# A change to a kernel

A Trainium2 kernel in raw Bass for eight cores. Each change is traced through the code before it is run; then its result is given, and at the end why.

## The inputs

From the reference program:

~~~python
kernel_name = 'mk_sandwich_d1_jaxref_1024_9f6f2f'
~~~

The reference program's inputs, by name, type and shape, before any split over the cores:

~~~text
L0_attn_x: float32 [8, 2048, 1024]
L0_attn_ln1_w: float32 [1024]
L0_attn_ln1_b: float32 [1024]
L0_attn_Wqk: float32 [256, 1024]
L0_attn_bqk: float32 [256]
L0_attn_Wv: float32 [2048, 1024]
L0_attn_bv: float32 [2048]
L0_attn_Wg: float32 [2048, 1024]
L0_attn_bg: float32 [2048]
L0_attn_Wo: float32 [1024, 2048]
L0_attn_bo: float32 [1024]
L0_attn_ln2_w: float32 [1024]
L0_attn_ln2_b: float32 [1024]
L0_attn_gamma: float32 [4, 256]
L0_attn_beta: float32 [4, 256]
L0_attn_pos_emb: float32 [65]
L0_ffn_W_fc: float32 [4096, 1024]
L0_ffn_b_fc: float32 [4096]
L0_ffn_A_fc: float32 [16, 1024]
L0_ffn_B_fc: float32 [4096, 16]
L0_ffn_W_proj: float32 [1024, 4096]
L0_ffn_b_proj: float32 [1024]
L0_ffn_A_proj: float32 [16, 4096]
L0_ffn_B_proj: float32 [1024, 16]
~~~

## The kernel

This version passes the check below. Parts that the changes do not touch are left out, as marked.

~~~python
import math
import numpy as np
import concourse.bass as bass
import concourse.mybir as mybir
from concourse.bass_utils import run_bass_kernel_spmd
F32 = mybir.dt.float32
BF16 = mybir.dt.bfloat16
AX = mybir.AxisListType.X
AF = mybir.ActivationFunctionType
OP = mybir.AluOpType
NCORES = 8
T = 2048
D = 1024
DQK = 256
E = 2048
FF = 4096
G = 64
NT = T // 128
ND = D // 128
NF = FF // 128
EPS = 1e-5
PI = math.pi
INV2PI = 1.0 / (2.0 * PI)
PI_LO = float(np.nextafter(np.float32(np.pi), np.float32(0.0)))
LORA_SCALING = 2.0
MAGIC = float(1.5 * 2 ** 23)
PORD = list(range(16, 20)) + list(range(24, 32)) + list(range(16)) + \
    list(range(20, 24))
HEAD_ORDER = (3, 0, 2, 1)
def proj_after(o1):
    return o1 >= 4 and o1 % 3 != 0
NP1 = sum(proj_after(o) for o in range(NF))
GATE_ORDER = [(g, k, e)
              for g, k in ((0, 0), (0, 1), (1, 0), (0, 2), (1, 1), (0, 3),
                           (1, 2), (1, 3), (2, 0), (2, 1), (2, 2), (2, 3),
                           (3, 0), (3, 1), (3, 2), (3, 3))
              for e in range(4)]
GATE_AT = {it: n for n, it in enumerate(GATE_ORDER)}
GATE_FILL = ((32, 34, 46), (46, 48, 59), (59, 61, 62), (62, 64, 64))
def gates_beside(k):
    if k == 0:
        return []
    return [(0, k - 1, e) for e in range(4)] + \
        ([(1, k - 2, e) for e in range(4)] if k > 1 else [])
def y_count(k, c):
    return c // 2 + 1 if k == 0 else 8 * k - 4 + c + 1
LN_STEPS = NT + 4
def ln_slots(i):
    return (0 if i < NT else 1 if i < NT + 2 else 2), (
        3 if i >= 4 else 2 if i >= 2 else 1)
class Count:
    def __init__(self):
        self.n = 0
    def up(self):
        self.n += 1
        return 1
def build_nc():
    nc = bass.Bass("TRN2", target_bir_lowering=False)
    dr = lambda name, shape, dt, kind: nc.dram_tensor(name, shape, dt, kind=kind).ap()
# ... lines 60 to 76 left out
    out_h = dr("out", [T, D], F32, "ExternalOutput")
    scr_q = nc.dram_tensor("scr_q", [2, 128], F32, kind="Internal").ap()
    x2_scr = nc.dram_tensor("scr_x2", [T, D], BF16, kind="Internal").ap()
    KB = 1024
    RU = 16512
    RW = RU + 64 * KB
    RY = RW + 64 * KB
    RX = RY + 32 * KB
    RS = RX + 16 * KB
    RC = RS + 16 * KB
    def at(name, cols, dt, offset):
        return nc.alloc_sbuf_tensor_at(name, [128, cols], dt, offset=offset)
    U = at("U", 32768, BF16, RU)
    H = at("H", 32768, BF16, RU)
    TAB = at("TAB", 32768, BF16, RU)
    ZX = at("ZX", 32768, BF16, RU)
    ANG = at("ANG", 16384, F32, RU)
    TABv = TAB[:, :].rearrange("p (k s c) -> p k s c", k=4, s=16)
    ANGv = ANG[:, :].rearrange("p (k s c) -> p k s c", k=4, s=8)
    TURN = ANGv[:, :, 2, :]
    RND = ANGv[:, :, 3, :]
    M1 = TABv[:, 0:2, 15, :]
    M2 = TABv[:, 2:4, 15, :]
    def u_at(k, ei):
        return U[:, (k * 16 + ei) * 512:(k * 16 + ei + 1) * 512]
    def zx_at(t):
        i = t % 8
        o = ((i // 2) * 16 + 11 + 2 * (i % 2)) * 512
        return ZX[:, o:o + 1024]
    V = at("V", 8192, BF16, RW)
    WA = at("WA", 4096, BF16, RW + 16 * KB)
    WC = at("WC", 4096, BF16, RW + 24 * KB)
    LKT = at("LKT", 4096, BF16, RW + 32 * KB)
    WB = at("WB", 4096, BF16, RW + 40 * KB)
    LQ = at("LQ", 4096, BF16, RW + 48 * KB)
    ATT = at("ATT", 2048, BF16, RW + 56 * KB)
    LINKV = at("LINKV", 1024, BF16, RW + 60 * KB)
    WQK = at("WQK", 2048, BF16, RW + 60 * KB)
    XB = [at("XB%d" % i, 1024, BF16, RW + o * KB)
          for i, o in enumerate((0, 2, 4, 58))]
    ZT = [at("ZT%d" % i, 1024, BF16, RW + o * KB)
          for i, o in enumerate((6, 8, 56))]
    OL = [at("OL%d" % i, 1024, BF16, RW + o * KB)
          for i, o in enumerate((10, 16))]
    Z2 = at("Z2", 2 * 1024, BF16, RW + 12 * KB)
    WF = WB
    WOL = at("WOL", 4096, BF16, RW + 32 * KB)
    WPJ = at("WPJ", 32 * 1024, BF16, RW)
    WPX = at("WPX", 4 * 1024, BF16, RX)
    WOX = at("WOX", 8 * 1024, BF16, RX)
    def wpj_at(f):
        if 20 <= f < 24:
            return WPX[:, (f - 20) * 1024:(f - 19) * 1024]
        return WPJ[:, f * 1024:(f + 1) * 1024]
    def wo_at(ei):
        if ei < 8:
            return WOX[:, ei * 1024:(ei + 1) * 1024]
        w = WC if ei < 12 else WOL
        return w[:, (ei % 4) * 1024:(ei % 4 + 1) * 1024]
    Y = at("Y", 16384, BF16, RY)
    OUT = at("OUT", 2 * 1024, F32, RY)
    X2T = at("X2T", 2 * 1024, BF16, RY + 8 * KB)
    def y_at(h, c, lo, n):
        o = (h * 8 + c) * 1024 + lo
        return Y[:, o:o + n]
    QK = at("QK", 2 * 1024, BF16, RX)
    UB = at("UB", 2 * 1024, BF16, RX + 4 * KB)
    LKF = at("LKF", 1024, BF16, RX + 8 * KB)
    QQ = at("QQ", 1024, BF16, RX + 10 * KB)
    QKK = at("QKK", 1024, BF16, RX + 12 * KB)
    SQ = at("SQ", 256, F32, RX + 14 * KB)
    BPJ = at("BPJ", 1024, BF16, RX + 8 * KB)
    APJ = at("APJ", 1024, BF16, RX + 10 * KB)
    BPJF = at("BPJF", 1024, F32, RX + 12 * KB)
    STG = at("STG", 4 * 1024, F32, RS)
    def stg_at(n):
        return STG[:, (n % 4) * 1024:(n % 4 + 1) * 1024]
    pos = [RC]
    def const(name, cols, dt):
        size = cols * (4 if dt == F32 else 2)
        t = at(name, cols, dt, pos[0])
        pos[0] += (size + 31) // 32 * 32
        return t
# ... lines 160 to 162 left out
    BRW = const("BRW", 1024, BF16)
    BV = at("BV", E, BF16, pos[0])
    BFCT = const("BFCT", 2048, BF16)
    AFC = const("AFC", 256, BF16)
    IDON = const("IDON", 256, BF16)
    IDENT = IDON[:, 0:128]
    ONES = IDON[:, 128:256]
    COLS = const("COLS", 146, F32)
    LN1W = COLS[:, 0:8]
    LN1B = COLS[:, 8:16]
    GAMT = COLS[:, 16:24]
    BETT = COLS[:, 24:32]
    BQK = COLS[:, 32:34]
    BGC = COLS[:, 34:50]
    BFCC = COLS[:, 50:82]
    BIAS64 = COLS[:, 82:146]
    PIDX = const("PIDX", 1, F32)
    FREQ = const("FREQ", 1, F32)
    HPI = const("HPI", 1, F32)
    EPSC = const("EPSC", 1, F32)
    E16 = const("E16", 1, F32)
    NE16 = const("NE16", 1, F32)
    PSC = const("PSC", 1, F32)
    ST6 = const("ST6", 4 * 12, F32)
    MV = const("MV", 2 * 8, F32)
    VR = const("VR", 2 * 4, F32)
    RV = const("RV", 2 * 4, F32)
    LA = const("LA", 2 * 4, F32)
    LB = const("LB", 2 * 4, F32)
    NM = const("NM", 2 * 4, F32)
    NHALF = const("NHALF", 4, F32)
    MXP = const("MXP", 64, F32)
    MXC = const("MXC", 2, F32)
    QS = const("QS", 8, F32)
    QS2 = const("QS2", 8, F32)
    FSC = at("FSC", 2 * 128, F32, RC + 4 * KB)
    T2P = at("T2P", 1024, BF16, RC)
    PP = [nc.alloc_psum_tensor("PP%d" % i, [128, 1024], F32) for i in range(4)]
    def ffn1_ps(h, o1):
        return PP[(o1 + 1) % 3 if h == 0 else o1 % 3]
    def bank(b):
        return PP[b // 2][:, (b % 2) * 512:(b % 2 + 1) * 512]
    sm = nc.alloc_semaphore
# ... lines 206 to 221 left out
    y2t_s = sm("z2_transposed")
    x2l_s = [sm("x2_tile0"), sm("x2_tile1")]
    ot_s = [sm("out_stored0"), sm("out_stored1")]
    idx_s = sm("iotas")
    turn_s = sm("turns")
    rs_s = sm("rsqrt_done")
    ms_s = sm("memsets")
    yTmm_s = sm("yT_mm")
    qkmm_s = sm("qk_mm")
    vmm_s = sm("v_mm")
    gmm_s = sm("gate_mm")
# ... lines 233 to 239 left out
    fmm_s = sm("ffn1_mm")
    t2mm_s = sm("lora2_mm")
    f2mm_s = sm("ffn2_mm")
    freq_s = sm("freqs")
    lns_s = sm("ln_sqrt")
    ab_s = sm("ln_bias")
    yev_s = sm("yT_out")
# ... lines 247 to 254 left out
    z2ev_s = sm("z2_out")
# ... lines 256 to 259 left out
    ofin_s = sm("ffn_ln_out")
    dv = sm("dve_step")
    ang_s = sm("angles")
    cosa_s = sm("cos_angles")
    xvar_s = sm("x_var")
    yd_s = sm("yT_out_vec")
    lnv_s = sm("ln_var")
    lnb_s = sm("ln_coefs")
    zdone_s = sm("z_tile")
    rope_s = sm("rope_done")
    lkev_s = sm("lkT_out")
# ... lines 271 to 278 left out
    out_s = sm("out_tile")
    with nc.Block() as block:
        @block.sync
        def _(sp):
            for n in range(NT):
                if n >= 4:
                    sp.wait_ge(zdone_s, n - 3)
                sp.dma_start(out=stg_at(n), in_=x_h[n * 128:(n + 1) * 128, :]
                             ).then_inc(stg_s[n % 4], 16)
            for i in range(64):
                if i < 4:
                    sp.wait_ge(zdone_s, 13 + i)
                else:
                    sp.wait_ge(mx_s, i - 3)
                src = wfc_h[i] if i < 32 else wpj_h[i - 32]
                sp.dma_start(out=stg_at(i), in_=src
                             ).then_inc(stg_s[i % 4], 16)
            def spread_max(r):
                sp.wait_ge(mxs_s, r + 1)
                sp.dma_start(out=scr_q[r:r + 1, :].rearrange("o p -> p o"),
                             in_=MXC[:, r:r + 1]).then_inc(qsc_s[r], 16)
                sp.wait_ge(qsc_s[r], 16)
                sp.dma_start(out=FSC[:, r * 128:(r + 1) * 128],
                             in_=scr_q[r:r + 1, :].broadcast_to([128, 128])
                             ).then_inc(qsc_s[r], 16)
            spread_max(0)
            sp.wait_ge(wo3_s, 16)
            for o1 in range(4):
                sp.wait_ge(mx_s, 61 + o1)
                sp.dma_start(out=stg_at(o1), in_=wfc_h[o1]
                             ).then_inc(stg_s[o1 % 4], 16)
            spread_max(1)
            order = [("f", o1) for o1 in range(4)]
            for o1 in range(4, NF):
                order.append(("f", o1))
                if proj_after(o1):
                    order.append(("p", sum(proj_after(o) for o in range(o1))))
            order += [("p", i) for i in range(NP1, NF)]
            order += [("f", NF + o1) for o1 in range(NF)]
            def transpose_z2(u):
                sp.wait_ge(z2ev_s, u + 1)
                if u:
                    sp.wait_ge(y2t_s, 16 * u)
                o = (u // 8) * 8192
                y3 = Y[:, o:o + 8192].rearrange("p (c k) -> p c k", c=8)
                sp.dma_start_transpose(
                    out=y3[:, :, (u % 8) * 128:(u % 8 + 1) * 128],
                    in_=Z2[:, (u % 2) * 1024:(u % 2 + 1) * 1024]
                ).then_inc(y2t_s, 16)
            for n in range(4, len(order)):
                if n == 8:
                    for u in range(13):
                        transpose_z2(u)
                if order[n - 1] in (("f", 7), ("f", 11), ("f", 15)):
                    transpose_z2(13 + order[n - 1][1] // 4 - 1)
                kind, i = order[n - 4]
                sp.wait_ge(q1_s if kind == "f" else q2_s, i + 1)
                kind, i = order[n]
                src = wfc_h[i % NF] if kind == "f" else wpj_h[PORD[i]]
                sp.dma_start(out=stg_at(n), in_=src
                             ).then_inc(stg_s[n % 4], 16)
        @block.gpsimd
        def _(g):
            def rstd(n, lo, hi):
                g.wait_ge(xvar_s, n + 1)
                g.tensor_tensor(out=RV[:, lo:hi], in0=VR[:, lo:hi],
                                in1=NHALF[:, 0:hi - lo], op=OP.pow
                                ).then_inc(rs_s, 1)
            def x_again(t):
                g.dma_start(out=XB[t % 4][:, :],
                            in_=x_h[t * 128:(t + 1) * 128, :]
                            ).then_inc(xb_s[t % 4], 16)
            g.iota(PIDX[:, :], [[1, 1]], channel_multiplier=1,
                   allow_small_or_imprecise_dtypes=True).then_inc(idx_s, 1)
            g.iota(RND, [[512, 4], [1, 512]], channel_multiplier=0,
                   allow_small_or_imprecise_dtypes=True).then_inc(idx_s, 1)
            g.memset(HPI[:, :], PI_LO / 2).then_inc(ms_s, 1)
            g.memset(EPSC[:, :], EPS).then_inc(ms_s, 1)
            g.memset(NHALF[:, :], -0.5).then_inc(ms_s, 1)
            for r in range(4):
                g.dma_start(out=BV[32 * r:32 * r + 1, :], in_=bv_h
# ... lines 360 to 407 left out
            g.dma_start(out=BFCT[:, :], in_=bfct_h).then_inc(bf_s, 16)
            for u in range(NT):
                xb = XB[u % 4][:, :]
                g.wait_ge(olnev_s, u + 1)
                g.wait_ge(xb_s[u % 4], 16 * (u // 4 + 1))
                g.tensor_tensor(out=xb, in0=xb, in1=OL[u % 2][:, :], op=OP.add
                                ).then_inc(x2_s, 1)
# ... lines 415 to 418 left out
                if 4 <= t < NT:
                    g.wait_ge(z2ev_s, t - 3)
                    g.wait_ge(st_s[t % 4], 16 * (t // 4))
                    x_again(t)
            g.wait_ge(womm_s, NT)
            g.dma_start(out=APJ[:, :], in_=apj_h).then_inc(late_s, 16)
            g.dma_start(out=BPJF[:, :], in_=bpj_h).then_inc(late_s, 16)
            for i in range(4):
                g.wait_ge(st_s[i], 16 * (NT // 4))
            g.wait_ge(fmm_s, NF)
            for t in range(NT + 2):
                if t >= 2:
                    u = t - 2
                    g.wait_ge(out_s, u + 1)
                    g.dma_start(out=out_h[u * 128:(u + 1) * 128, :],
                                in_=OUT[:, (u % 2) * 1024:(u % 2 + 1) * 1024]
                                ).then_inc(ot_s[u % 2], 16)
                if t < NT:
                    g.dma_start(out=X2T[:, (t % 2) * 1024:(t % 2 + 1) * 1024],
                                in_=x2_scr[t * 128:(t + 1) * 128, :]
                                ).then_inc(x2l_s[t % 2], 16)
            g.wait_ge(ot_s[0], 16 * 8)
            g.wait_ge(ot_s[1], 16 * 8)
        @block.tensor
        def _(pe):
            def lk_transpose(r):
                pe.wait_ge(rope_s, 4 * r + 1)
                for c2 in range(2):
                    if r < 3:
                        pe.wait_ge(yev_s, y_count(r + 1, 6 + c2))
                    elif c2 == 0:
                        pe.wait_ge(att_s, r)
                    else:
                        pe.wait_ge(lkev_s, 2 * r)
                    for tt in range(4):
                        m = pe.matmul(bank(6 + c2)[:, tt * 128:(tt + 1) * 128],
                                      LKF[:, c2 * 512 + tt * 128:
                                          c2 * 512 + (tt + 1) * 128],
                                      IDENT, start=True, stop=True)
                    m.then_inc(lktmm_s, 1)
            def scores(r):
                pe.wait_ge(rope_s, 4 * r + 3)
                pe.wait_ge(lkev_s, 2 * r + 1)
                for p in range(4):
                    for c2 in range(2):
                        m = pe.matmul(bank(6)[:, p * 128:(p + 1) * 128],
                                      QKK[:, c2 * 512 + p * 128:
                                          c2 * 512 + (p + 1) * 128],
                                      QQ[:, c2 * 512 + p * 128:
                                         c2 * 512 + (p + 1) * 128],
                                      start=c2 == 0, stop=c2 == 1)
                m.then_inc(scmm_s, 1)
# ... lines 471 to 508 left out
            def gate_chunk(gr, k):
                for e in range(4):
                    gate_item(gr, k, e)
            def linkv(gr):
                pe.wait_ge(vev_s, 16 * (gr + 1))
                if gr == 0:
                    pe.wait_ge(lkev_s, 8)
                for m2 in range(2):
                    for t in range(NT):
                        m = pe.matmul(bank(m2),
                                      LKT[:, t * DQK + m2 * 128:
                                          t * DQK + (m2 + 1) * 128],
                                      V[:, t * 512:(t + 1) * 512],
                                      start=t == 0, stop=t == NT - 1)
                    m.then_inc(lkvmm_s, 1)
# ... lines 524 to 571 left out
            def y_transpose0():
                for tt in range(4):
                    pe.wait_ge(zdone_s, tt + 1)
                    for c in range(ND):
                        m = pe.matmul(bank(c)[:, tt * 128:(tt + 1) * 128],
                                      zx_at(tt)[:, c * 128:(c + 1) * 128],
                                      IDENT, start=True, stop=True)
                        if tt == 3:
                            m.then_inc(yTmm_s, 1)
# ... lines 581 to 674 left out
            def lora1(h):
                for nh in range(2):
                    for c in range(ND):
                        for j in range(4):
                            m = pe.matmul(
                                PP[3][32 * j:32 * j + 32,
                                      nh * 512:(nh + 1) * 512],
                                AFC[:, c * 32:(c + 1) * 32],
                                y_at(h, c, nh * 512, 512),
                                start=c == 0, stop=c == ND - 1)
                m.then_inc(t1mm_s, 1)
# ... lines 686 to 719 left out
            def lora2(h):
# ... lines 721 to 732 left out
                m.then_inc(t2mm_s, 1)
            def ffn2_step(ps, i, f, first):
                for nh in range(2):
                    pe.matmul(ps[:, nh * 512:(nh + 1) * 512],
                              H[:, f * 1024 + i * 128:
                                f * 1024 + (i + 1) * 128],
                              wpj_at(f)[:, nh * 512:(nh + 1) * 512],
                              start=first, stop=False)
            def ffn2_end(ps, i):
                for nh in range(2):
                    m = pe.matmul(ps[:, nh * 512:(nh + 1) * 512],
                                  T2P[:, i * 128:(i + 1) * 128],
                                  BPJ[:, nh * 512:(nh + 1) * 512],
                                  start=False, stop=True)
                m.then_inc(f2mm_s, 1)
            pe.wait_ge(gt_s, 64)
            for t in range(5, NT):
# ... lines 750 to 767 left out
            for i in range(3, 8):
# ... lines 769 to 776 left out
                if i == 4:
                    pe.wait_ge(ofin_s, 4)
                    pe.wait_ge(y2t_s, 16 * NT)
                    lora1(1)
            for o1 in range(NF):
                ffn1(1, o1)
            pe.wait_ge(ofin_s, 8)
            lora2(1)
            for i in range(8):
                ps = PP[(i + 2) % 3]
                if i < 3:
                    pe.wait_ge(hev_s, 62 + i)
                else:
                    pe.wait_ge(ofin_s, 8 + i - 2)
                for f in range(NF):
                    ffn2_step(ps, i, f, f == 0)
                if i == 0:
                    pe.wait_ge(t2ev_s, 2)
                ffn2_end(ps, i)
        @block.scalar
        def _(a):
# ... lines 798 to 822 left out
            def v_out(gr, k):
                for tt in range(4):
                    n = 16 * gr + 4 * k + tt
                    a.wait_ge(vmm_s, n + 1)
                    t = 4 * k + tt
                    a.activation(out=V[:, t * 512:(t + 1) * 512],
                                 in_=bank(tt), func=AF.Silu
                                 ).then_inc(vev_s, 1)
            def gate_out(gr, k, e):
                n = GATE_AT[gr, k, e]
                a.wait_ge(gmm_s, n + 1)
                ei = 4 * gr + e
                a.activation(out=u_at(k, ei), in_=bank(4 + n % 2),
                             func=AF.Silu, bias=BGC[:, ei:ei + 1]
                             ).then_inc(gev_s, 1)
            def y_out(k, c):
                a.wait_ge(yTmm_s, 8 * k + c + 1)
                b = c if k == 0 else 4 + c % 4 if k == 1 else 6 + c % 2
                a.activation(out=y_at(k // 2, c, (k % 2) * 512, 512),
                             in_=bank(b), func=ident,
                             bias=LN1B[:, c:c + 1], scale=LN1W[:, c:c + 1]
                             ).then_inc(yev_s, 1)
            def qk_out(k):
                for qc in range(2):
                    a.wait_ge(qkmm_s, 2 * k + qc + 1)
                    q = (k % 2) * 1024 + qc * 512
                    a.activation(out=QK[:, q:q + 512], in_=bank(4 + qc),
                                 func=AF.Silu, bias=BQK[:, qc:qc + 1]
                                 ).then_inc(qkev_s, 1)
# ... lines 852 to 899 left out
            def ln_step(i):
                o = (i % 2) * 4
                lo, hi = ln_slots(i)
                a.wait_ge(lnv_s, i + 1)
                a.activation(out=LA[:, o + lo:o + hi], in_=RV[:, o + lo:o + hi],
                             func=AF.Sqrt).then_inc(lns_s, 1)
                a.wait_ge(lns_s, i + 1)
                for j in range(lo, hi):
                    a.activation(out=LB[:, o + j:o + j + 1],
                                 in_=NM[:, o + j:o + j + 1], func=ident,
                                 scale=LA[:, o + j:o + j + 1]
                                 ).then_inc(ab_s, k_ab.up())
                a.wait_ge(ab_s, k_ab.n)
                if 2 <= i <= NT + 1:
                    u = i - 2
                    if u >= 2:
                        a.wait_ge(x2_s, u - 1)
                    a.activation(out=OL[u % 2][:, :], in_=ZT[u % 3][:, :],
                                 func=ident, bias=LB[:, o + 1:o + 2],
                                 scale=LA[:, o + 1:o + 2]).then_inc(olnev_s, 1)
                if i < NT:
                    if i == 1:
                        a.wait_ge(pamm_s, 60)
                    a.activation(out=ZT[i % 3][:, :],
                                 in_=PP[i % 3][:, :], func=ident,
                                 bias=LB[:, o:o + 1], scale=LA[:, o:o + 1]
                                 ).then_inc(zev_s, 1)
                if i >= 4:
                    u = i - 4
                    if u >= 2:
                        a.wait_ge(y2t_s, 16 * (u - 1))
                    a.activation(out=Z2[:, (u % 2) * 1024:(u % 2 + 1) * 1024],
                                 in_=XB[u % 4][:, :],
                                 func=ident, bias=LB[:, o + 2:o + 3],
                                 scale=LA[:, o + 2:o + 3]).then_inc(z2ev_s, 1)
            def h_out(h, o1):
                n = h * NF + o1
                a.wait_ge(fmm_s, n + 1)
                ps = ffn1_ps(h, o1)
                a.activation(out=H[:, o1 * 1024:(o1 + 1) * 1024],
                             in_=ps[:, :], func=AF.Gelu,
                             bias=BFCC[:, o1:o1 + 1], scale=QS[:, 3:4]
                             ).then_inc(hev_s, 1)
            def lora1_out(h):
                a.wait_ge(t1mm_s, h + 1)
                a.activation(out=T1[:, :], in_=PP[3][:, :], func=ident,
                             scale=QS[:, 5:6]).then_inc(t1ev_s, 1)
            def lora2_out(h):
                a.wait_ge(t2mm_s, h + 1)
                a.activation(out=T2P[:, :], in_=PP[3][:, :], func=ident,
                             bias=E16[:, :], scale=QS2[:, 5:6]
                             ).then_inc(t2ev_s, 1)
            def final_out(t, ps):
                o = (t % 2) * 4
                a.wait_ge(lnv_s, LN_STEPS + t + 1)
                a.activation(out=LA[:, o + 3:o + 4], in_=RV[:, o:o + 1],
                             func=AF.Sqrt).then_inc(lns_s, 1)
                a.wait_ge(lnb_s, t + 1)
                if t >= 2:
                    a.wait_ge(ot_s[t % 2], 16 * (t // 2))
                a.activation(out=OUT[:, (t % 2) * 1024:(t % 2 + 1) * 1024],
                             in_=ps[:, :], func=ident, bias=LB[:, o:o + 1],
                             scale=LA[:, o:o + 1]).then_inc(ofin_s, 1)
            for i in range(NT):
                ln_step(i)
            a.wait_ge(qs_s, 1)
            lora1_out(0)
            ln_step(16)
            for o1 in range(NF):
                h_out(0, o1)
                if o1 in (1, 5, 9):
                    ln_step(17 + o1 // 4)
            a.wait_ge(qs_s, 3)
            a.wait_ge(late_s, 32)
            a.activation(out=BPJ[:, :], in_=BPJF[:, :], func=ident,
                         scale=PSC[:, :]).then_inc(bpj_s, 1)
            lora2_out(0)
            for t in range(8):
# ... lines 978 to 986 left out
        def _(v):
# ... lines 988 to 990 left out
            def stats(lo, hi, st, mv):
                v.bn_stats(out=ST6[:, st * 12:st * 12 + 6], in_=lo
                           ).then_inc(dv, k_dv.up())
                v.bn_stats(out=ST6[:, st * 12 + 6:st * 12 + 12], in_=hi
                           ).then_inc(dv, k_dv.up())
                v.wait_ge(dv, k_dv.n)
                v.bn_aggr(out=mv, in_=ST6[:, st * 12:st * 12 + 12]
                          ).then_inc(dv, k_dv.up())
            def stage_wait():
                n = staged[0]
                staged[0] += 1
                v.wait_ge(stg_s[n % 4], 16 * (n // 4 + 1))
                return stg_at(n)
            def x_stats(k, t0, t1, n, lo=0):
                par = k % 2
                mv3 = MV[:, par * 8:par * 8 + 8].rearrange(
                    "p (t s) -> p t s", s=2)
                for tt in range(t0, t1):
                    x = stage_wait()
                    stats(x[:, 0:512], x[:, 512:1024], tt, mv3[:, tt, :])
                if n is not None:
                    o = par * 4
                    v.wait_ge(dv, k_dv.n)
                    v.tensor_scalar(out=VR[:, o + lo:o + t1],
                                    in0=mv3[:, lo:t1, 1],
                                    scalar1=1.0 + EPS, scalar2=EPS * EPS,
                                    op0=OP.mult, op1=OP.add
                                    ).then_inc(xvar_s, 1)
# ... lines 1019 to 1031 left out
            def y_out0(c):
                v.wait_ge(yTmm_s, c + 1)
                v.tensor_scalar(out=y_at(0, c, 0, 512), in0=bank(c),
                                scalar1=LN1W[:, c:c + 1],
                                scalar2=LN1B[:, c:c + 1],
                                op0=OP.mult, op1=OP.add).then_inc(yd_s, 1)
            def angles():
                v.wait_ge(idx_s, 2)
                v.wait_ge(freq_s, 1)
                v.tensor_scalar(out=TURN, in0=RND, scalar1=FREQ[:, 0:1],
                                scalar2=INV2PI, op0=OP.mult, op1=OP.mult
                                ).then_inc(ang_s, 1)
                v.wait_ge(ang_s, 1)
                v.tensor_scalar(out=RND, in0=TURN, scalar1=MAGIC,
                                scalar2=MAGIC, op0=OP.add, op1=OP.subtract
                                ).then_inc(ang_s, 1)
            def cos_angles():
                v.wait_ge(turn_s, 1)
                v.scalar_tensor_tensor(out=RND, in0=TURN, scalar=0.25,
                                       in1=TURN, op0=OP.is_ge,
                                       op1=OP.subtract).then_inc(cosa_s, 1)
# ... lines 1053 to 1086 left out
            def lk_out(r):
                for c2 in range(2):
                    v.wait_ge(lktmm_s, 2 * r + c2 + 1)
                    v.tensor_copy(
                        out=LKT3[:, 4 * r:4 * r + 4, c2 * 128:(c2 + 1) * 128],
                        in_=bank(6 + c2).rearrange("p (t k) -> p t k", t=4)
                    ).then_inc(lkev_s, 1)
# ... lines 1094 to 1128 left out
            def gated(gr, k, e0):
                for e in (e0, e0 + 1):
                    n = 16 * gr + 4 * k + e
                    u = u_at(k, 4 * gr + e)
                    v.wait_ge(pamm_s, n + 1)
                    v.wait_ge(gev_s, GATE_AT[gr, k, e] + 1)
                    v.tensor_tensor(out=u, in0=bank(6 + n % 2), in1=u,
                                    op=OP.mult).then_inc(gt_s, 1)
# ... lines 1137 to 1159 left out
            def quantise(qsl, dst, done_s):
                w = stage_wait()
                v.tensor_scalar(out=w, in0=w, scalar1=qsl[:, 2:3],
                                scalar2=MAGIC, op0=OP.mult, op1=OP.add
                                ).then_inc(dv, k_dv.up())
                v.wait_ge(dv, k_dv.n)
                v.tensor_single_scalar(out=dst, in_=w, scalar=MAGIC,
                                       op=OP.subtract).then_inc(done_s, 1)
            def quant_fc(n):
                if n >= 4:
                    v.wait_ge(fmain_s, n - 3)
                quantise(QS, WF[:, (n % 4) * 1024:(n % 4 + 1) * 1024], q1_s)
            def quant_pj(i):
                if i == 0:
                    v.wait_ge(womm_s, NT)
                if i == 8:
                    v.wait_ge(olnev_s, NT)
                if i == 9:
                    v.wait_ge(z2ev_s, NT)
                    v.wait_ge(st_s[3], 16 * (NT // 4))
                if i == 12:
                    v.wait_ge(womm_s, NT)
                    v.wait_ge(y2t_s, 16 * NT)
                    for b in range(3):
                        v.wait_ge(st_s[b], 16 * (NT // 4))
                quantise(QS2, wpj_at(PORD[i]), q2_s)
            def ln_small(o, lo, hi, mv3):
                v.wait_ge(dv, k_dv.n)
                v.tensor_scalar(out=VR[:, o + lo:o + hi],
                                in0=mv3[:, lo:hi, 1], scalar1=1.0, scalar2=EPS,
                                op0=OP.mult, op1=OP.add
                                ).then_inc(dv, k_dv.up())
                v.tensor_single_scalar(out=NM[:, o + lo:o + hi],
                                       in_=mv3[:, lo:hi, 0], scalar=-1.0,
                                       op=OP.mult).then_inc(dv, k_dv.up())
                v.wait_ge(dv, k_dv.n)
                v.reciprocal(out=RV[:, o + lo:o + hi], in_=VR[:, o + lo:o + hi]
                             ).then_inc(lnv_s, 1)
            def ln_step(i):
                par = i % 2
                mv3 = MV[:, par * 8:par * 8 + 8].rearrange(
                    "p (t s) -> p t s", s=2)
                nx3 = MV[:, 8 - par * 8:16 - par * 8].rearrange(
                    "p (t s) -> p t s", s=2)
                if i < NT:
                    v.wait_ge(womm_s, i + 1)
                    ps = PP[i % 3]
                    stats(ps[:, 0:512], ps[:, 512:1024], 0, mv3[:, 0, :])
                ln_small(par * 4, *ln_slots(i), mv3)
                if 1 <= i <= NT:
                    u = i - 1
                    z = ZT[u % 3]
                    v.wait_ge(zev_s, u + 1)
                    v.tensor_mul(out=z[:, :], in0=z[:, :], in1=LN2W[:, :]
                                 ).then_inc(dv, k_dv.up())
                    v.wait_ge(dv, k_dv.n)
                    v.tensor_add(out=z[:, :], in0=z[:, :], in1=LN2B[:, :]
                                 ).then_inc(dv, k_dv.up())
                    v.wait_ge(dv, k_dv.n)
                    stats(z[:, 0:512], z[:, 512:1024], 1, nx3[:, 1, :])
                if 3 <= i <= NT + 2:
                    u = i - 3
                    xb = XB[u % 4]
                    v.wait_ge(x2_s, u + 1)
                    stats(xb[:, 0:512], xb[:, 512:1024], 2, nx3[:, 2, :])
            def final(t, ps):
                o = (t % 2) * 4
                mv = MV[:, (t % 2) * 8:(t % 2) * 8 + 2]
                v.wait_ge(f2mm_s, t + 1)
                stats(ps[:, 0:512], ps[:, 512:1024], 0, mv)
                v.wait_ge(dv, k_dv.n)
                v.scalar_tensor_tensor(
                    out=VR[:, o:o + 1], in0=mv[:, 1:2], scalar=QS2[:, 4:5],
                    in1=EPSC[:, :], op0=OP.mult, op1=OP.add
                ).then_inc(dv, k_dv.up())
                v.wait_ge(dv, k_dv.n)
                v.reciprocal(out=RV[:, o:o + 1], in_=VR[:, o:o + 1]
                             ).then_inc(lnv_s, 1)
                v.wait_ge(lns_s, LN_STEPS + t + 1)
                v.tensor_tensor(out=LA[:, o:o + 1], in0=LA[:, o + 3:o + 4],
                                in1=QS2[:, 3:4], op=OP.mult
                                ).then_inc(dv, k_dv.up())
                v.wait_ge(dv, k_dv.n)
                v.scalar_tensor_tensor(
                    out=LB[:, o:o + 1], in0=mv[:, 0:1], scalar=-1.0,
                    in1=LA[:, o:o + 1], op0=OP.mult, op1=OP.mult
                ).then_inc(lnb_s, 1)
            def final_add(t):
                ou = OUT[:, (t % 2) * 1024:(t % 2 + 1) * 1024]
                v.wait_ge(ofin_s, t + 1)
                v.wait_ge(x2l_s[t % 2], 16 * (t // 2 + 1))
                v.tensor_add(out=ou, in0=ou,
                             in1=X2T[:, (t % 2) * 1024:(t % 2 + 1) * 1024]
                             ).then_inc(out_s, 1)
            angles()
            x_stats(0, 0, 2, 0)
            x_stats(0, 2, 3, None)
# ... lines 1257 to 1263 left out
            v.tensor_single_scalar(out=E16[:, :], in_=PIDX[:, :], scalar=16.0,
                                   op=OP.is_equal).then_inc(dv, k_dv.up())
            v.wait_ge(dv, k_dv.n)
            v.tensor_scalar(out=NE16[:, :], in0=E16[:, :], scalar1=-1.0,
                            scalar2=1.0, op0=OP.mult, op1=OP.add
                            ).then_inc(dv, k_dv.up())
            v.wait_ge(ms_s, 4)
            x_stats(1, 0, 2, None)
# ... lines 1272 to 1321 left out
                out=PSC[:, :], in0=E16[:, :], scalar=QS2[:, 2:3],
                in1=NE16[:, :], op0=OP.mult, op1=OP.add
            ).then_inc(qs_s, 1)
            for i in range(8, NT + 1):
                ln_step(i)
            n_pj = 0
            for o1 in range(4, NF):
                quant_fc(o1)
                if o1 in (5, 9, 13):
                    ln_step(17 + o1 // 4 - 1)
                if proj_after(o1):
                    quant_pj(n_pj)
                    n_pj += 1
# ... lines 1335 to 1353 left out
    def by_group(w):
        wt = np.asarray(w).T.reshape(8, 128, 4, 512)
        return ct(wt.transpose(2, 1, 0, 3).reshape(4, 128, 4096))
# ... lines 1357 to 1404 left out
def kernel(**inputs):
    in_maps = _prep_inputs(inputs)
    nc = build_nc()
    res = run_bass_kernel_spmd(nc, in_maps, core_ids=list(range(NCORES)))
    out = np.stack([np.asarray(r["out"]) for r in res.results], axis=0)
    return out.astype(np.float32)
~~~

## The check

Each version is built for the chip and then run in the instruction-level simulator with its race detector on. The run must end, and the outputs must be finite and agree with the reference within bounds. A version can fail by a data race, a semaphore race, a deadlock, NaN or inf, wrong values, a read of memory that it has not written, or a refusal by the build. The simulator fills memory that was never written with NaN and refuses most reads of bytes that still belong to an earlier tile.

## Change 1, to the kernel above

~~~diff
--- before.py
+++ after.py
@@ -24,12 +24,13 @@
 PI_LO = float(np.nextafter(np.float32(np.pi), np.float32(0.0)))
 LORA_SCALING = 2.0
 MAGIC = float(1.5 * 2 ** 23)
-PORD = list(range(16, 20)) + list(range(24, 32)) + list(range(16)) + \
-    list(range(20, 24))
+PORD = list(range(24, 28)) + list(range(16, 20)) + list(range(28, 32)) + \
+    list(range(16)) + list(range(20, 24))
 HEAD_ORDER = (3, 0, 2, 1)
 def proj_after(o1):
-    return o1 >= 4 and o1 % 3 != 0
-NP1 = sum(proj_after(o) for o in range(NF))
+    return o1 >= 8 and o1 % 3 != 0
+NP0 = 4
+NP1 = NP0 + sum(proj_after(o) for o in range(NF))
 GATE_ORDER = [(g, k, e)
               for g, k in ((0, 0), (0, 1), (1, 0), (0, 2), (1, 1), (0, 3),
                            (1, 2), (1, 3), (2, 0), (2, 1), (2, 2), (2, 3),
@@ -45,6 +46,7 @@
 def y_count(k, c):
     return c // 2 + 1 if k == 0 else 8 * k - 4 + c + 1
 LN_STEPS = NT + 4
+LN_ACT = NT + 1
 def ln_slots(i):
     return (0 if i < NT else 1 if i < NT + 2 else 2), (
         3 if i >= 4 else 2 if i >= 2 else 1)
@@ -222,10 +224,12 @@
     y2t_s = sm("z2_transposed")
     x2l_s = [sm("x2_tile0"), sm("x2_tile1")]
     ot_s = [sm("out_stored0"), sm("out_stored1")]
+    otl_s = [sm("out_half0"), sm("out_half1")]
     idx_s = sm("iotas")
     turn_s = sm("turns")
     rs_s = sm("rsqrt_done")
     ms_s = sm("memsets")
+    lnp_s = sm("ln_coefs_pool")
     yTmm_s = sm("yT_mm")
     qkmm_s = sm("qk_mm")
     vmm_s = sm("v_mm")
@@ -240,6 +244,7 @@
     fmm_s = sm("ffn1_mm")
     t2mm_s = sm("lora2_mm")
     f2mm_s = sm("ffn2_mm")
+    f2h_s = sm("ffn2_half")
     freq_s = sm("freqs")
     lns_s = sm("ln_sqrt")
     ab_s = sm("ln_bias")
@@ -264,7 +269,6 @@
     xvar_s = sm("x_var")
     yd_s = sm("yT_out_vec")
     lnv_s = sm("ln_var")
-    lnb_s = sm("ln_coefs")
     zdone_s = sm("z_tile")
     rope_s = sm("rope_done")
     lkev_s = sm("lkT_out")
@@ -309,10 +313,12 @@
                              ).then_inc(stg_s[o1 % 4], 16)
             spread_max(1)
             order = [("f", o1) for o1 in range(4)]
+            order += [("p", i) for i in range(NP0)]
             for o1 in range(4, NF):
                 order.append(("f", o1))
                 if proj_after(o1):
-                    order.append(("p", sum(proj_after(o) for o in range(o1))))
+                    order.append(("p", NP0 + sum(proj_after(o)
+                                                 for o in range(o1))))
             order += [("p", i) for i in range(NP1, NF)]
             order += [("f", NF + o1) for o1 in range(NF)]
             def transpose_z2(u):
@@ -325,18 +331,26 @@
                     out=y3[:, :, (u % 8) * 128:(u % 8 + 1) * 128],
                     in_=Z2[:, (u % 2) * 1024:(u % 2 + 1) * 1024]
                 ).then_inc(y2t_s, 16)
+            ahead = {("f", 4): range(0, 7), ("f", 5): range(7, 9),
+                     ("f", 6): range(9, 11), ("f", 7): range(11, 13),
+                     ("f", 9): (13,), ("f", 11): (14,), ("f", 13): (15,)}
             for n in range(4, len(order)):
-                if n == 8:
-                    for u in range(13):
-                        transpose_z2(u)
-                if order[n - 1] in (("f", 7), ("f", 11), ("f", 15)):
-                    transpose_z2(13 + order[n - 1][1] // 4 - 1)
+                for u in ahead.get(order[n], ()):
+                    transpose_z2(u)
                 kind, i = order[n - 4]
                 sp.wait_ge(q1_s if kind == "f" else q2_s, i + 1)
                 kind, i = order[n]
                 src = wfc_h[i % NF] if kind == "f" else wpj_h[PORD[i]]
                 sp.dma_start(out=stg_at(n), in_=src
                              ).then_inc(stg_s[n % 4], 16)
+            for nh in range(2):
+                cols = slice(nh * 512, (nh + 1) * 512)
+                sp.wait_ge(out_s, NT + nh)
+                sp.dma_start(out=out_h[T - 128:T, cols],
+                             in_=OUT[:, 1024 + nh * 512:1536 + nh * 512]
+                             ).then_inc(otl_s[nh], 16)
+            sp.wait_ge(otl_s[0], 16)
+            sp.wait_ge(otl_s[1], 16)
         @block.gpsimd
         def _(g):
             def rstd(n, lo, hi):
@@ -344,6 +358,17 @@
                 g.tensor_tensor(out=RV[:, lo:hi], in0=VR[:, lo:hi],
                                 in1=NHALF[:, 0:hi - lo], op=OP.pow
                                 ).then_inc(rs_s, 1)
+            def ln_coefs(i):
+                lo, hi = ln_slots(i)
+                a, b = (i % 2) * 4 + lo, (i % 2) * 4 + hi
+                g.wait_ge(lnv_s, i + 1)
+                g.tensor_tensor(out=LA[:, a:b], in0=VR[:, a:b],
+                                in1=NHALF[:, 0:hi - lo], op=OP.pow
+                                ).then_inc(lnp_s, 1)
+                g.wait_ge(lnp_s, 2 * (i - LN_ACT) + 1)
+                g.tensor_tensor(out=LB[:, a:b], in0=NM[:, a:b],
+                                in1=LA[:, a:b], op=OP.mult
+                                ).then_inc(lnp_s, 1)
             def x_again(t):
                 g.dma_start(out=XB[t % 4][:, :],
                             in_=x_h[t * 128:(t + 1) * 128, :]
@@ -408,6 +433,8 @@
             g.dma_start(out=BFCT[:, :], in_=bfct_h).then_inc(bf_s, 16)
             for u in range(NT):
                 xb = XB[u % 4][:, :]
+                if u == NT - 1:
+                    ln_coefs(LN_ACT)
                 g.wait_ge(olnev_s, u + 1)
                 g.wait_ge(xb_s[u % 4], 16 * (u // 4 + 1))
                 g.tensor_tensor(out=xb, in0=xb, in1=OL[u % 2][:, :], op=OP.add
@@ -420,13 +447,15 @@
                     g.wait_ge(z2ev_s, t - 3)
                     g.wait_ge(st_s[t % 4], 16 * (t // 4))
                     x_again(t)
+            for i in range(LN_ACT + 1, LN_STEPS):
+                ln_coefs(i)
             g.wait_ge(womm_s, NT)
             g.dma_start(out=APJ[:, :], in_=apj_h).then_inc(late_s, 16)
             g.dma_start(out=BPJF[:, :], in_=bpj_h).then_inc(late_s, 16)
             for i in range(4):
                 g.wait_ge(st_s[i], 16 * (NT // 4))
             g.wait_ge(fmm_s, NF)
-            for t in range(NT + 2):
+            for t in range(NT + 1):
                 if t >= 2:
                     u = t - 2
                     g.wait_ge(out_s, u + 1)
@@ -438,7 +467,7 @@
                                 in_=x2_scr[t * 128:(t + 1) * 128, :]
                                 ).then_inc(x2l_s[t % 2], 16)
             g.wait_ge(ot_s[0], 16 * 8)
-            g.wait_ge(ot_s[1], 16 * 8)
+            g.wait_ge(ot_s[1], 16 * 7)
         @block.tensor
         def _(pe):
             def lk_transpose(r):
@@ -738,6 +767,18 @@
                                 f * 1024 + (i + 1) * 128],
                               wpj_at(f)[:, nh * 512:(nh + 1) * 512],
                               start=first, stop=False)
+            def ffn2_halves(ps, i):
+                for nh in range(2):
+                    cols = slice(nh * 512, (nh + 1) * 512)
+                    for f in range(NF):
+                        pe.matmul(ps[:, cols],
+                                  H[:, f * 1024 + i * 128:
+                                    f * 1024 + (i + 1) * 128],
+                                  wpj_at(f)[:, cols], start=f == 0,
+                                  stop=False)
+                    m = pe.matmul(ps[:, cols], T2P[:, i * 128:(i + 1) * 128],
+                                  BPJ[:, cols], start=False, stop=True)
+                    m.then_inc(f2mm_s if nh else f2h_s, 1)
             def ffn2_end(ps, i):
                 for nh in range(2):
                     m = pe.matmul(ps[:, nh * 512:(nh + 1) * 512],
@@ -788,6 +829,9 @@
                     pe.wait_ge(hev_s, 62 + i)
                 else:
                     pe.wait_ge(ofin_s, 8 + i - 2)
+                if i == 7:
+                    ffn2_halves(ps, i)
+                    break
                 for f in range(NF):
                     ffn2_step(ps, i, f, f == 0)
                 if i == 0:
@@ -900,16 +944,20 @@
             def ln_step(i):
                 o = (i % 2) * 4
                 lo, hi = ln_slots(i)
-                a.wait_ge(lnv_s, i + 1)
-                a.activation(out=LA[:, o + lo:o + hi], in_=RV[:, o + lo:o + hi],
-                             func=AF.Sqrt).then_inc(lns_s, 1)
-                a.wait_ge(lns_s, i + 1)
-                for j in range(lo, hi):
-                    a.activation(out=LB[:, o + j:o + j + 1],
-                                 in_=NM[:, o + j:o + j + 1], func=ident,
-                                 scale=LA[:, o + j:o + j + 1]
-                                 ).then_inc(ab_s, k_ab.up())
-                a.wait_ge(ab_s, k_ab.n)
+                if i < LN_ACT:
+                    a.wait_ge(lnv_s, i + 1)
+                    a.activation(out=LA[:, o + lo:o + hi],
+                                 in_=RV[:, o + lo:o + hi],
+                                 func=AF.Sqrt).then_inc(lns_s, 1)
+                    a.wait_ge(lns_s, i + 1)
+                    for j in range(lo, hi):
+                        a.activation(out=LB[:, o + j:o + j + 1],
+                                     in_=NM[:, o + j:o + j + 1], func=ident,
+                                     scale=LA[:, o + j:o + j + 1]
+                                     ).then_inc(ab_s, k_ab.up())
+                    a.wait_ge(ab_s, k_ab.n)
+                else:
+                    a.wait_ge(lnp_s, 2 * (i - LN_ACT) + 2)
                 if 2 <= i <= NT + 1:
                     u = i - 2
                     if u >= 2:
@@ -952,14 +1000,23 @@
             def final_out(t, ps):
                 o = (t % 2) * 4
                 a.wait_ge(lnv_s, LN_STEPS + t + 1)
-                a.activation(out=LA[:, o + 3:o + 4], in_=RV[:, o:o + 1],
-                             func=AF.Sqrt).then_inc(lns_s, 1)
-                a.wait_ge(lnb_s, t + 1)
+                a.activation(out=LA[:, o:o + 1], in_=RV[:, o:o + 1],
+                             func=AF.Sqrt, scale=QS2[:, 4:5]
+                             ).then_inc(lns_s, 1)
+                a.wait_ge(lns_s, LN_ACT + t + 1)
+                a.activation(out=LB[:, o:o + 1], in_=NM[:, o:o + 1],
+                             func=ident, scale=LA[:, o:o + 1]
+                             ).then_inc(ab_s, k_ab.up())
+                a.wait_ge(ab_s, k_ab.n)
                 if t >= 2:
                     a.wait_ge(ot_s[t % 2], 16 * (t // 2))
-                a.activation(out=OUT[:, (t % 2) * 1024:(t % 2 + 1) * 1024],
-                             in_=ps[:, :], func=ident, bias=LB[:, o:o + 1],
-                             scale=LA[:, o:o + 1]).then_inc(ofin_s, 1)
+                for lo, n in ((0, 1024),) if t < NT - 1 else \
+                        ((0, 512), (512, 512)):
+                    at_o = (t % 2) * 1024 + lo
+                    a.activation(out=OUT[:, at_o:at_o + n],
+                                 in_=ps[:, lo:lo + n], func=ident,
+                                 bias=LB[:, o:o + 1], scale=LA[:, o:o + 1]
+                                 ).then_inc(ofin_s, 1)
             for i in range(NT):
                 ln_step(i)
             a.wait_ge(qs_s, 1)
@@ -967,8 +1024,8 @@
             ln_step(16)
             for o1 in range(NF):
                 h_out(0, o1)
-                if o1 in (1, 5, 9):
-                    ln_step(17 + o1 // 4)
+                if o1 in (1, 3, 5):
+                    ln_step(LN_ACT + o1 // 2)
             a.wait_ge(qs_s, 3)
             a.wait_ge(late_s, 32)
             a.activation(out=BPJ[:, :], in_=BPJF[:, :], func=ident,
@@ -1170,7 +1227,7 @@
                     v.wait_ge(fmain_s, n - 3)
                 quantise(QS, WF[:, (n % 4) * 1024:(n % 4 + 1) * 1024], q1_s)
             def quant_pj(i):
-                if i == 0:
+                if i == 4:
                     v.wait_ge(womm_s, NT)
                 if i == 8:
                     v.wait_ge(olnev_s, NT)
@@ -1183,18 +1240,26 @@
                     for b in range(3):
                         v.wait_ge(st_s[b], 16 * (NT // 4))
                 quantise(QS2, wpj_at(PORD[i]), q2_s)
-            def ln_small(o, lo, hi, mv3):
+            def ln_small(i, mv3):
+                lo, hi = ln_slots(i)
+                o = (i % 2) * 4
                 v.wait_ge(dv, k_dv.n)
                 v.tensor_scalar(out=VR[:, o + lo:o + hi],
                                 in0=mv3[:, lo:hi, 1], scalar1=1.0, scalar2=EPS,
                                 op0=OP.mult, op1=OP.add
                                 ).then_inc(dv, k_dv.up())
-                v.tensor_single_scalar(out=NM[:, o + lo:o + hi],
-                                       in_=mv3[:, lo:hi, 0], scalar=-1.0,
-                                       op=OP.mult).then_inc(dv, k_dv.up())
-                v.wait_ge(dv, k_dv.n)
-                v.reciprocal(out=RV[:, o + lo:o + hi], in_=VR[:, o + lo:o + hi]
-                             ).then_inc(lnv_s, 1)
+                if i < LN_ACT:
+                    v.tensor_single_scalar(out=NM[:, o + lo:o + hi],
+                                           in_=mv3[:, lo:hi, 0], scalar=-1.0,
+                                           op=OP.mult).then_inc(dv, k_dv.up())
+                    v.wait_ge(dv, k_dv.n)
+                    v.reciprocal(out=RV[:, o + lo:o + hi],
+                                 in_=VR[:, o + lo:o + hi]).then_inc(lnv_s, 1)
+                else:
+                    v.wait_ge(dv, k_dv.n)
+                    v.tensor_single_scalar(out=NM[:, o + lo:o + hi],
+                                           in_=mv3[:, lo:hi, 0], scalar=-1.0,
+                                           op=OP.mult).then_inc(lnv_s, 1)
             def ln_step(i):
                 par = i % 2
                 mv3 = MV[:, par * 8:par * 8 + 8].rearrange(
@@ -1205,7 +1270,7 @@
                     v.wait_ge(womm_s, i + 1)
                     ps = PP[i % 3]
                     stats(ps[:, 0:512], ps[:, 512:1024], 0, mv3[:, 0, :])
-                ln_small(par * 4, *ln_slots(i), mv3)
+                ln_small(i, mv3)
                 if 1 <= i <= NT:
                     u = i - 1
                     z = ZT[u % 3]
@@ -1225,32 +1290,41 @@
             def final(t, ps):
                 o = (t % 2) * 4
                 mv = MV[:, (t % 2) * 8:(t % 2) * 8 + 2]
-                v.wait_ge(f2mm_s, t + 1)
-                stats(ps[:, 0:512], ps[:, 512:1024], 0, mv)
+                if t < NT - 1:
+                    v.wait_ge(f2mm_s, t + 1)
+                    stats(ps[:, 0:512], ps[:, 512:1024], 0, mv)
+                else:
+                    v.wait_ge(f2h_s, 1)
+                    v.bn_stats(out=ST6[:, 0:6], in_=ps[:, 0:512]
+                               ).then_inc(dv, k_dv.up())
+                    v.wait_ge(f2mm_s, NT)
+                    v.bn_stats(out=ST6[:, 6:12], in_=ps[:, 512:1024]
+                               ).then_inc(dv, k_dv.up())
+                    v.wait_ge(dv, k_dv.n)
+                    v.bn_aggr(out=mv, in_=ST6[:, 0:12]
+                              ).then_inc(dv, k_dv.up())
                 v.wait_ge(dv, k_dv.n)
                 v.scalar_tensor_tensor(
                     out=VR[:, o:o + 1], in0=mv[:, 1:2], scalar=QS2[:, 4:5],
                     in1=EPSC[:, :], op0=OP.mult, op1=OP.add
                 ).then_inc(dv, k_dv.up())
+                v.tensor_single_scalar(out=NM[:, o:o + 1], in_=mv[:, 0:1],
+                                       scalar=-1.0, op=OP.mult
+                                       ).then_inc(dv, k_dv.up())
                 v.wait_ge(dv, k_dv.n)
                 v.reciprocal(out=RV[:, o:o + 1], in_=VR[:, o:o + 1]
                              ).then_inc(lnv_s, 1)
-                v.wait_ge(lns_s, LN_STEPS + t + 1)
-                v.tensor_tensor(out=LA[:, o:o + 1], in0=LA[:, o + 3:o + 4],
-                                in1=QS2[:, 3:4], op=OP.mult
-                                ).then_inc(dv, k_dv.up())
-                v.wait_ge(dv, k_dv.n)
-                v.scalar_tensor_tensor(
-                    out=LB[:, o:o + 1], in0=mv[:, 0:1], scalar=-1.0,
-                    in1=LA[:, o:o + 1], op0=OP.mult, op1=OP.mult
-                ).then_inc(lnb_s, 1)
             def final_add(t):
-                ou = OUT[:, (t % 2) * 1024:(t % 2 + 1) * 1024]
-                v.wait_ge(ofin_s, t + 1)
                 v.wait_ge(x2l_s[t % 2], 16 * (t // 2 + 1))
-                v.tensor_add(out=ou, in0=ou,
-                             in1=X2T[:, (t % 2) * 1024:(t % 2 + 1) * 1024]
-                             ).then_inc(out_s, 1)
+                for j, (lo, n) in enumerate(
+                        ((0, 1024),) if t < NT - 1 else
+                        ((0, 512), (512, 512))):
+                    at_o = (t % 2) * 1024 + lo
+                    v.wait_ge(ofin_s, t + 1 + j)
+                    v.tensor_add(out=OUT[:, at_o:at_o + n],
+                                 in0=OUT[:, at_o:at_o + n],
+                                 in1=X2T[:, at_o:at_o + n]
+                                 ).then_inc(out_s, 1)
             angles()
             x_stats(0, 0, 2, 0)
             x_stats(0, 2, 3, None)
@@ -1322,13 +1396,15 @@
                 out=PSC[:, :], in0=E16[:, :], scalar=QS2[:, 2:3],
                 in1=NE16[:, :], op0=OP.mult, op1=OP.add
             ).then_inc(qs_s, 1)
-            for i in range(8, NT + 1):
+            for i in range(8, LN_ACT + 1):
                 ln_step(i)
-            n_pj = 0
+                if i in (9, 11, 13, 15):
+                    quant_pj((i - 9) // 2)
+            n_pj = NP0
             for o1 in range(4, NF):
                 quant_fc(o1)
-                if o1 in (5, 9, 13):
-                    ln_step(17 + o1 // 4 - 1)
+                if o1 in (6, 8):
+                    ln_step(LN_ACT + o1 // 2 - 2)
                 if proj_after(o1):
                     quant_pj(n_pj)
                     n_pj += 1
~~~

### Trace

1. The hunks in order.
 - `PORD`, `proj_after`, `NP0`, `NP1`: order of the projection weights.
 - `LN_ACT` = 17.
 - Semaphores: `otl_s`, `lnp_s`, `f2h_s` come, `lnb_s` goes.
 - SP: `order` gains p0..p3, `ahead` spreads the transposes, the last tile is stored in halves.
 - GpSimd: `ln_coefs` for steps 17..19 writes LA and LB; the final loop is one trip shorter.
 - PE: `ffn2_halves` at i=7.
 - ScalarE: `ln_step` takes LA/LB from GpSimd from 17 on; `final_out` computes LA and LB itself; steps 17, 18, 19 run after h_out 1, 3, 5.
 - VectorE: `quant_pj` waits, `ln_small`, `final`, `final_add`, ln_step 17 moved forward, 18 and 19 at o1 6 and 8.

2. Are the bytes of PORD[0..3] = 24..27 free that early? They are RW+48..56 KB, which is LQ. ZT2 starts at 56 KB and WOL ends at 40 KB. `quant_pj(0)` follows DVE ln_step(9), which waited `womm_s` 10, so the PE is past attention. PORD[4..7] = 16..19 is WOL, behind `if i == 4: v.wait_ge(womm_s, NT)`. Index 8 is 28 (ZT2) and index 9 is 29 (XB3), with their old waits. From index 12 the list is unchanged.

3. Do SP and DVE agree on staging? DVE takes f0..3 (partly unseen), p0..p3 after steps 9, 11, 13, 15, then f4..f8, p4, f9, f10, p5. SP's order is the same. New `proj_after` is true 16 times in 8..31, so NP1 = 20. The counts agree.

4. Can SP block the rest?
 - Before f4 (n=8), transposes 0..6 need `z2ev_s` 7, from scalar step 10. p0..p3 are already loaded, so DVE runs on.
 - Scalar step 12 writes Z2 u=8 and needs y2t of 7 transposes; 0..6 supply them.
 - Transposes 11 and 12 before f7 need z2ev 13, from scalar step 16.
 - f8 (n=12) needs q1 5; p4 needs q1 6. Transpose 13, before f9, needs z2ev 14 from step 17, which follows h_out 1.
 - Scalar step 19 (u=15) needs 14 transposes, 0..13, reachable with q1 6. Transpose 15, before f13, needs z2ev 16. `quant_pj(12)` comes at o1=20, later.
 No cycle appears.

5. Can the coefficient chain block? DVE step 17 increments `lnv_s` to 18 inside `ln_small`, before it waits for `x2_s` 15. GpSimd's `ln_coefs(17)` at u=15 then gives lnp 2. Scalar step 17 waits 2, step 18 waits 4, step 19 waits 6. DVE step 19 follows `quant_fc(8)`, which needs `fmain_s` 5, so ffn1(0,4). Scalar at h_out 5 does not hold that one back. It completes.

6. Are the GpSimd operands legal and written? LA, LB, VR, NM and NHALF are SBUF. Widths are 2, 1, 1, and NHALF has 4 columns. VR is written and waited for on `dv` before NM increments `lnv_s`. The pow of var+EPS replaces sqrt of the reciprocal, so values hold.

7. Now the overwrites by GpSimd. `ln_coefs(17)` writes LA[5:7] and LB[5:7]. Scalar step 15 read columns 5 and 6, its last read being the Z2 activation. GpSimd has already waited `olnev_s` 15 at u=14, which scalar increments in step 16. The Trainium skill's PSUM page calls the ScalarE queue strict FIFO, so that read is behind. `ln_coefs(18)` writes column 2, last read in scalar step 16; `olnev_s` 16 from step 17 covers it.

8. `ln_coefs(19)`: i%2 = 1, lo=2, hi=3, so it writes column 6 of LA and LB. Who reads column 6 last? Scalar step 17 has o=4 and i >= 4, and its Z2 activation for u=13 uses `bias=LB[:, o + 2:o + 3]` and `scale=LA[:, o + 2:o + 3]`: column 6. That instruction comes after the `olnev_s` 16 increment in the same step, so `olnev_s` 16 does not cover it. It signals `z2ev_s` 14.

9. What does GpSimd know before it writes? `g.wait_ge(lnv_s, 20)`, from DVE step 19.
 - DVE step 18 waited `x2_s` 16, so the add of u=15, so `olnev_s` 16: before the read.
 - `quant_fc(8)` waited `fmain_s` 5, so ffn1(0,4). Its PSUM is PP[2], last held by ffn1(0,1), so the reuse requires hev 2, from h_out(0,1). That precedes scalar step 17. The body of `ffn1` is left out; hev 3 would first be required by PP[0] at ffn1(0,5).
 - The stage wait for f8 goes through SP, whose latest z2ev wait by then is 13 (transpose 12). Transpose 13 is placed before f9.
 - GpSimd's own z2ev waits stop at t-3 = 12.
 None reaches z2ev 14 or a later ScalarE completion. The read in step 17 and the writes in `ln_coefs(19)` have no printed order. Step 17's Z2 may also stand at `a.wait_ge(y2t_s, 16 * 12)` while the others go on. The old code had ScalarE write these columns itself, behind its own waits on `lns_s` and `ab_s` in step 18, which gave the order.

10. Do the tail counts hold? `lns_s` counts 17, then `LN_ACT + t + 1`. `lnv_s` counts 20, then finals. `ofin_s` and `out_s` both end at 17, against waits 16 and 17. GpSimd stores u=0..14, so ot_s[0] = 128 and ot_s[1] = 112, as waited. SP's OUT columns 1024..2048 are tile 15.

11. `ffn2_halves` at t=15: PP[0], behind ofin 13. DVE reads bank 0 after `f2h_s` while the PE writes the other 2 KiB bank, so no collision. `f2mm_s` ends at 16.

12. Final scaling: sqrt(RV * QS2[4]) equals the old sqrt(RV) * QS2[3] if slot 4 is the square of slot 3, which the VR formula implies; `scales` is unseen. DVE's overwrite of NM[o] and RV[o] at tile t lost the `lns_s` wait. It needs `final_add(t-2)` earlier on DVE, and that loop is left out, so nothing is claimed.

13. Weighing: the staging, transpose and tail counts close. The open place is column 6 of LA and LB, read by scalar step 17 and overwritten by `ln_coefs(19)`, one FFN step too early to inherit an order. A happens-before detector should report it though timing would usually hide it. A stricter wait in the unseen `ffn1` would close it. The forecast is a data race, with real room for a pass.

Verdict before the run: it fails with a data race (chance of passing: 45 in 100).

### Result

The version failed with a data race.

~~~text
RaceCondition: Single-core race (core 0)
WRITE(LA_104) without proper synchronization with prior op READ(LA_104) which is Activation instruction #320, but this WRITE is only synchronized with Activation instructions through #319.
Prior Instruction I-6690 : ACT Activation out=[dt.bfloat16@Z2_66_set+1024:[[2048, 128], [1, 1024]]] in=[dt.bfloat16@XB1_58_set:[[1024, 128], [1, 1024]], dt.float32@LB_105_set+6:[[8, 128], [1, 1]], dt.float32@LA_104_set+6:[[8, 128], [1, 1]], 0] func=ActivationFunctionType.Identity  update:S[z2_out]++1
Current Instruction I-715 :  PL TensorTensor out=[dt.float32@LA_104_set+6:[[8, 128], [1, 1]]] in=[dt.float32@VR_102_set+6:[[8, 128], [1, 1]], dt.float32@NHALF_107_set:[[4, 128], [1, 1]]] op=AluOpType.pow  update:S[ln_coefs_pool]++1
~~~

## Trying a fix

Steps 8 and 9 found it. LA_104 column 6 is read by scalar step 17's Z2 activation, #320; the Pool pow in `ln_coefs(19)` is ordered only through #319. The repair must make GpSimd wait for `z2ev_s` 14, before LB's column is rewritten too.

~~~diff
--- before.py
+++ after.py
@@ -362,4 +362,5 @@
                 lo, hi = ln_slots(i)
                 a, b = (i % 2) * 4 + lo, (i % 2) * 4 + hi
+                g.wait_ge(z2ev_s, i - 5)
                 g.wait_ge(lnv_s, i + 1)
                 g.tensor_tensor(out=LA[:, a:b], in0=VR[:, a:b],
~~~

Step i-2 on ScalarE writes Z2 tile i-6 and brings `z2ev_s` to i-5, so the counts 12, 13 and 14 cover the last readers of both LA and LB. Counts 12 and 13 are already implied. Count 14 needs `y2t_s` for 12 transposes, the last placed before f7, and none needs `ln_coefs(19)`, so no cycle appears. The remaining risk is a second race in the final tiles, where the `lns_s` wait before NM and RV reuse went away and the loop is left out. Chance of passing: 82 in 100.

The patched version passed the check.

The run confirms that `z2ev_s` 14 orders both writes of column 6, with no deadlock; the patched version was not run on a chip. The patch cures the fault. Counts 12 and 13 are already implied, so only `ln_coefs(19)` gains an order, and it gives up an early start before step 17's Z2 activation. The forecast's "before NM and RV reuse" is half false: the old `final` never wrote NM; the change added that write.

## Why change 1 failed

The rule, from the message and the code, is that an overwrite on another engine must be ordered after the last reader's completion, by a wait on that reader's increment or on a later one that implies it. In the passing kernel ScalarE itself wrote column 6 of LA and LB, and its own waits on `lns_s` and `ab_s` in step 18 put the write after the read. The overview skill page calls unsynced concurrent access a real hazard. A chip could therefore scale tile 13 with tile 15's coefficients, though timing may usually hide it; not run.

The trace in hindsight. The forecast was right. Steps 8 and 9 decided it, with the exact pair, column and missing count.

Step 9 has one false sentence: "Step 17's Z2 may also stand at `a.wait_ge(y2t_s, 16 * 12)`". SP waits for that same 192 in `transpose_z2(12)`, before it loads f7. DVE's step 19 follows `quant_fc(8)`, which needs f8, so that wait is already met by then. The race needs only a late start or a long run of the activation.

Steps 9 and 13 left room for a stricter wait in the left-out `ffn1`; the message settles that none there covers the read. Step 12's doubt about NM and RV rested on a left-out loop, and the patched version passes with those lines unchanged. Its sentence that the overwrite of NM "lost the `lns_s` wait" is false, since the old `final` had no such overwrite; for RV it holds. The same holds for its guess about `scales`.

To carry over. When the writer of a small double-buffered coefficient tile moves to another engine, find the last instruction that reads each reused column, and check that the new writer is ordered after that instruction, by its own increment or by a later one that implies it. `olnev_s` 15 and 16 did this for `ln_coefs(17)` and `ln_coefs(18)`; an earlier increment in the same step does not.
